# A change to a kernel

A Trainium2 kernel in raw Bass. Each change is traced through the code before it is run; then its result is given, and at the end why.

## The inputs

The reference program's inputs, by name, type and shape:

~~~text
L0_attn_x: float32 [16, 256, 128]
L0_attn_norm_w: float32 [128]
L0_attn_Win: float32 [128, 256]
L0_attn_b_in: float32 [256]
L0_attn_conv_w: float32 [256, 1, 4]
L0_attn_conv_b: float32 [256]
L0_attn_A: float32 [256, 16, 16]
L0_attn_Bm: float32 [256, 16, 1]
L0_attn_Cm: float32 [256, 1, 16]
L0_attn_Wout: float32 [256, 128]
L0_attn_b_out: float32 [128]
L0_ffn_router_w: float32 [128, 64]
L0_ffn_shared_gate_w: float32 [128, 64]
L0_ffn_shared_up_w: float32 [128, 64]
L0_ffn_shared_down_w: float32 [64, 128]
L0_ffn_expert_gate_k: float32 [64, 128, 64]
L0_ffn_expert_up_k: float32 [64, 128, 64]
L0_ffn_expert_down_k: float32 [64, 64, 128]
L1_attn_W_charge: float32 [1, 128]
L1_attn_b_charge: float32 [1]
L1_attn_W_shell: float32 [64, 128]
L1_attn_b_shell: float32 [64]
L1_attn_omega: float32 [32, 64]
L1_attn_rff_bias: float32 [32]
L1_attn_W_combine: float32 [64, 320]
L1_attn_W_v: float32 [128, 128]
L1_attn_b_v: float32 [128]
L1_attn_W_out: float32 [128, 128]
L1_attn_b_out: float32 [128]
L1_attn_log_temp: float32 []
L1_ffn_router_w: float32 [8, 128]
L1_ffn_w1: float32 [128, 1024]
L1_ffn_w2: float32 [1024, 128]
L2_attn_Wq: float32 [128, 128]
L2_attn_Wk: float32 [128, 128]
L2_attn_Wv: float32 [128, 128]
L2_attn_Wp: float32 [128, 128]
L2_attn_bp: float32 [128]
L2_attn_conv_w: float32 [128, 3]
L2_attn_conv_b: float32 [128]
L2_ffn_W1: float32 [4, 128, 512]
L2_ffn_b1: float32 [4, 512]
L2_ffn_W2: float32 [4, 512, 128]
L2_ffn_b2: float32 [4, 128]
L2_ffn_Wu: float32 [128, 1]
L2_ffn_bu: float32 [1]
L3_attn_Wk: float32 [128, 128]
L3_attn_Wv: float32 [128, 128]
L3_attn_Wr: float32 [128, 128]
L3_attn_Wo: float32 [128, 128]
L3_attn_time_decay: float32 [128]
L3_attn_time_first: float32 [128]
L3_attn_mix_k: float32 [1, 1, 128]
L3_attn_mix_v: float32 [1, 1, 128]
L3_attn_mix_r: float32 [1, 1, 128]
L3_ffn_Wg: float32 [8, 128, 128]
L3_ffn_Wu: float32 [8, 128, 128]
L3_ffn_Wd: float32 [8, 128, 128]
L3_ffn_Wr: float32 [128, 8]
L3_ffn_temperature: float32 [1]
~~~

## The kernel

This version passes the check below. Parts that the changes do not touch are left out, as marked.

~~~python
from contextlib import ExitStack
import concourse.bass as bass
from concourse import mybir
F32 = mybir.dt.float32
F32R = mybir.dt.float32r
BF16 = mybir.dt.bfloat16
ALU = mybir.AluOpType
ACT = mybir.ActivationFunctionType
AX_X = mybir.AxisListType.X
P = 128
BATCH, SEQ, D = 16, 256, 128
TOKENS = BATCH * SEQ
TILES = TOKENS // P
GROUP = 512
GROUPS = TOKENS // GROUP
# ... lines 16 to 21 left out
class Chip:
    def __init__(self, nc, io, stack):
        self.nc, self.io, self.stack = nc, io, stack
        self.spent = []
    def sb(self, name, shape, dt=F32, stack=None):
        return (stack or self.stack).enter_context(self.nc.sbuf_tensor(name, shape, dt))
# ... lines 28 to 31 left out
    def at(self, name, shape, dt, offset):
        return self.nc.alloc_sbuf_tensor_at(name, shape, dt, offset=offset)
    def sem(self, name, stack=None):
        if stack is None:
            return self.stack.enter_context(self.nc.semaphore(name))
        handle = self.nc.alloc_semaphore(name=name)
        stack.callback(self.spent.append, handle)
        return handle
# ... lines 40 to 43 left out
def share(k):
# ... lines 45 to 57 left out
    k.yT = k.sb("y_features", [P, GROUP])
# ... lines 59 to 63 left out
    k.ypsum = k.ps("ypsum")
    k.turn = k.ps("turn")
    k.consts_done = k.sem("consts_done")
    k.loads = [k.sem(f"load{i}") for i in range(9)]
# ... lines 68 to 92 left out
        self.kind, self.e, self.index = kind, experts, index
        self.logits = 1 if kind == "steps" else experts
class Chain:
    def __init__(self, eng, sem, base):
        self.eng, self.sem, self.base, self.n = eng, sem, base, 0
    def then(self, instruction):
        self.n += 1
        instruction.then_inc(self.sem, 1)
        self.eng.wait_ge(self.sem, self.base + self.n)
ROUTE_LINKS = {1: 8, 2: 3, 3: 21}
def share_routes(k):
    k.mask_rows = {kind: k.nc.dram_tensor(f"mask_rows_{kind}", (e, TOKENS), F32, kind="Internal").ap()
                   for kind, e in (("top8", 64), ("top2", 8), ("steps", 4), ("zone", 8))}
    k.mask_out = [k.sem(f"mask_out{g}") for g in range(GROUPS)]
# ... lines 107 to 109 left out
    k.masks_done = k.sem("masks_done")
    k.tables_done = k.sem("tables_done")
    k.tables_link = k.sem("tables_link")
    k.params_in = k.sem("params_in")
    k.params_done = k.sem("params_done")
def build_tables(k, block):
    @block.gpsimd
    def _(pool):
        link = Chain(pool, k.tables_link, 0)
        link.then(pool.memset(k.lower[:, :, :], 1.0))
        link.then(pool.affine_select(out=k.lower[:, :, :], in_=k.lower[:, :, :], compare_op=ALU.is_gt,
                                     fill=0.0, base=0, pattern=[[1, 8], [-1, 8]], channel_multiplier=0))
# ... lines 122 to 130 left out
class Moe:
    def __init__(self, name, kind, chunks, route, unit, sources, shared=None, load=None):
        self.name, self.kind, self.chunks, self.route = name, kind, chunks, route
# ... lines 134 to 142 left out
        self.before = k.load_count[:self.slots]
# ... lines 144 to 147 left out
    def wait_load(self, eng, c):
        load = self.load_of(c)
        slot = load % self.slots
        eng.wait_ge(self.loaded[slot], self.before[slot] + 16 * len(self.sources) * (load // self.slots + 1))
# ... lines 152 to 160 left out
    def load_one(self, sp, load):
        at, slot = load * self.step, load % self.slots
        here = slot * self.step
        for i, src in enumerate(self.sources):
            experts, chunks = src.shape[1], self.chunks
            out = self.raw[:, i, here:here + self.step, :]
            if at < chunks:
                src = src[:, at * experts // chunks:(at + self.step) * experts // chunks, :]
            else:
                src = self.shared[i]
                out = self.raw[0:64, i, here, :] if i == 2 else self.raw[:, i, here, 0:64]
            sp.dma_start(out, src).then_inc(self.loaded[slot], 16)
    def pieces(self, c):
        at = c % (self.slots * self.step)
        if self.shared and c == self.all - 1:
            return [(self.raw[:, 0:2, at, 0:64], self.hi[:, 0:2, c, 0:64], self.lo[:, 0:2, c, 0:64]),
                    (self.raw[0:64, 2, at, :], self.hi[0:64, 2, c, :], self.lo[0:64, 2, c, :])]
        return [(self.raw[:, :, at, :], self.hi[:, :, c, :], self.lo[:, :, c, :])]
def share_params(k):
    k.later_rows = {l: k.nc.dram_tensor(f"later_consts{l}_rows", (P, CONSTS[l]), F32, kind="Internal").ap() for l in (2, 3)}
    k.later_out = k.sem("later_out")
# ... lines 182 to 188 stand in the diff
    k.router_parts = (router_hi, router_lo)
    k.router_hi = {kind: router_hi[:, at:at + P] for kind, at in first.items()}
    k.router_lo = {kind: router_lo[:, at:at + P] for kind, at in first.items()}
def load_params(k, block, early):
    io, (router_hi, router_lo) = k.io, k.router_parts
    router = k.sb("router_raw", [P, router_hi.shape[1]], F32, early)
    temp = k.sb("temp", [P, 1], F32, early)
    @block.sync
    def _(sp):
        n = 0
        with k.nc.allow_non_contiguous_dma(reason="a few columns of parameters"):
            for out, src in (
                (router[:, 0:64], io["L0_ffn_router_w"]),
                (router[:, 64:72], io["L1_ffn_router_w"].rearrange("e d -> d e")),
                (router[:, 72:73], io["L2_ffn_Wu"]),
                (router[:, 73:81], io["L3_ffn_Wr"]),
# ... lines 205 to 211 stand in the diff
        k.params_total = n
        sp.wait_ge(k.params_in, n)
    @block.vector
    def _(dve):
        link = Chain(dve, k.params_done, 0)
# ... lines 217 to 221 left out
ROUTES = {"ffn0": Route("top8", 64, 0), "ffn1": Route("top2", 8, 1),
          "ffn2": Route("steps", 4, 2), "ffn3": Route("zone", 8, 3)}
# ... lines 224 to 239 left out
def events(k, stage, names, stack):
    return {n: k.sem(f"{stage}_{n}", stack) for n in names.split()}
# ... lines 242 to 244 left out
CONSTS = {l: 12 * P + sum(n for _, n in PLAIN[l]) for l in (2, 3)}
# ... lines 246 to 248 left out
    at = 0
# ... lines 250 to 262 left out
class Prepare:
    def __init__(self, k, stack):
        io, a = k.io, k.a
        self.k, self.raw, self.loads = k, {}, []
        sb = lambda name, shape, dt=F32: k.sb(f"prep_{name}", shape, dt, stack)
# ... lines 268 to 270 left out
        self.sb = sb
# ... lines 272 to 298 left out
        self.dist = sb("dist", [P, 384])
        self.distant = sb("distant", [P, 384])
        self.bank = [k.ps(f"prep{i}", stack=stack) for i in range(2)]
        self.ev = events(k, "prep", "in tables act turned copied rest small taken pe2 whole hi kept temp", stack)
# ... lines 303 to 312 left out
        self.raw[name] = self.sb(f"raw_{name}", shape)
        self.loads.append((self.raw[name][:, :], src))
    def part(self, i):
        return self.bank[i // 4 % 2][:, (i % 4) * P:(i % 4 + 1) * P]
    def load_some(self, eng, half):
        k = self.k
        with k.nc.allow_non_contiguous_dma(reason="a few columns of parameters"):
            for t, src in self.loads[:self.squares][half::2]:
                eng.dma_start(t, src).then_inc(k.params_in, 16)
            for t, src in self.loads[self.squares:][half::2]:
                eng.dma_start(t, src).then_inc(self.ev["in"], 16)
# ... lines 324 to 329 left out
        k, ev = self.k, self.ev
# ... lines 331 to 336 left out
        k, ev, bank, raw = self.k, self.ev, self.bank, self.raw
# ... lines 338 to 348 left out
        k, ev, raw = self.k, self.ev, self.raw
# ... lines 350 to 355 left out
        ev, raw, a = self.ev, self.raw, self.k.a
# ... lines 357 to 363 left out
    def take(self, act, i):
        ev, raw, a = self.ev, self.raw, self.k.a
        name, out = self.turns[i]
        if out is not None:
            act.activation(out, self.part(i), ACT.Copy).then_inc(ev["copied"], 1)
        else:
# ... lines 370 to 372 left out
            act.activation(a[f"old_{m}"][0][:, :], self.part(i), ACT.Copy, scale=self.rest[m][:, 0:1]).then_inc(ev["copied"], 1)
    def take_others(self, act):
        ev, raw, a, bank = self.ev, self.raw, self.k.a, self.bank
# ... lines 376 to 389 left out
        ev, raw, a, out = self.ev, self.raw, self.k.a, self.bank[0]
# ... lines 391 to 398 left out
        ev, raw, a = self.ev, self.raw, self.k.a
# ... lines 400 to 407 left out
    def fill(self, dve):
        ev, raw, a = self.ev, self.raw, self.k.a
# ... lines 410 to 416 left out
        ev, raw, a = self.ev, self.raw, self.k.a
# ... lines 418 to 424 left out
    def tables(self, pool):
        a, dist = self.k.a, self.dist
# ... lines 427 to 444 left out
        ev = self.ev
# ... lines 446 to 449 left out
def send_masks(k, sp, r):
    rows = k.mask_rows[r.kind]
    for g in range(GROUPS):
        sp.wait_ge(k.masks_done, r.index * GROUPS + g + 1)
        sp.dma_start(rows[:, g * GROUP:(g + 1) * GROUP], k.weights_t[0:r.e, g * GROUP:(g + 1) * GROUP])\
          .then_inc(k.mask_out[g], 16)
class Bank:
    def __init__(self, psum):
        self.psum, self.sem, self.value = psum, None, 0
    def claim(self, pe):
        if self.sem is not None:
            pe.wait_ge(self.sem, self.value)
        return self.psum
    def until(self, sem, value):
        self.sem, self.value = sem, value
class Host:
    def __init__(self, moe, index, first):
        self.moe, self.index, self.first = moe, index, first
        self.kind, self.chunks = moe.kind, moe.all
        self.gated = moe.kind == "gated"
        self.n_down = len(moe.sources) - 1
        self.end = first + GROUPS * self.chunks
        self.shared = moe.shared is not None
        self.direct = index > 0
    def at(self, g, c):
        return self.first + g * self.chunks + c
    def masked(self, c):
        return not (self.shared and c == self.chunks - 1)
    def mask_of(self, c):
        return c * self.moe.masks // self.moe.chunks
class Plan:
    def __init__(self, moes):
        self.hosts, self.chunk, self.counted, self.up = [], [], [], []
        for i, moe in enumerate(moes):
            host = Host(moe, i, len(self.chunk))
            self.hosts.append(host)
            for g in range(GROUPS):
                for c in range(host.chunks):
                    self.chunk.append((host, g, c))
                    self.counted.append((self.counted[-1] if self.counted else 0) + host.gated)
                    self.up.append((self.up[-1] if self.up else 0) + host.gated)
# ... lines 491 to 497 stand in the diff
                    counts[m % MASK_RING] += 16 * host.moe.per_row
                    self.masks.append([key, at, at, counts[m % MASK_RING]])
                self.masks[self.mask_no[key]][2] = at
        order = sorted(self.steps("pe"), key=lambda s: s[0])
        turns = [s for s in order if s[1] == "y_turn"]
        self.turn = {s[2:]: n for n, s in enumerate(turns)}
        self.norm = {s: n for n, s in enumerate(s[2:] for s in turns if s[2:4] != ("moe", 3))}
        self.route = {s[3:]: n for n, s in enumerate(s for s in order if s[1] == "affinities")}
        self.links, total = {}, 0
        for key in self.route:
            self.links[key] = total
            total += ROUTE_LINKS[key[0]]
        self.fill = {s[2:]: n for n, s in enumerate(s for s in self.steps("act") if s[1] == "y")}
        for engine in ("pe", "act", "dve", "pool"):
# ... lines 512 to 521 left out
    def place(self, kind, l, g, off):
        host = self.hosts[l if kind == "moe" else l - 1]
        if (kind, l) in (('moe', 0), ('att', 1)):
# ... lines 525 to 527 left out
        at = host.first + (g + 1) * host.chunks + off + shift
        edge = self.hosts[1].first + 11
        if (kind, l) == ("att", 1) and at >= edge:
            if off < 44:
                return edge + (at - edge) * 0.62 + (6.2 if g == 7 else 0)
            post = self.hosts[1].first + (17, 33)[g - 6]
            return post + off - 44 if off <= 52 else post + 12 + (off - 54) * 0.85
        return at
    def steps(self, engine):
        out = []
        for l in range(4):
            for g in range(GROUPS):
                out += [(self.place("moe", l, g, off), name, "moe", l, g) for off, name in MOE_STEPS[engine]
# ... lines 541 to 546 stand in the diff
                    out.append((first + c * every + (engine == "dve"), "split", "moe", l, c))
        if engine == "act":
            out += [(self.hosts[1].first + 11, "consts", "att", 2, 0), (self.hosts[1].first + 60, "consts", "att", 3, 0)]
        return sorted(out, key=lambda s: s[0])
MASK_RING, A_RING, DOWN_LAG, MASK_AHEAD = 5, 4, 3, 5
B_RING, DIRECT_LAG = 8, 5
NORM_STEPS = ("y_turn", "x_turn", "normalize", "hi", "add", "moments", "lo", "rstd")
ROUTE_STEPS = ("affinities", "weights", "choose")
# ... lines 555 to 588 left out
def flow(k, io, first_at):
# ... lines 590 to 594 left out
    plan = Plan((k.ffn0, ffn1(io), ffn2(io), ffn3(io)))
    hosts = plan.hosts
    s = hosts[0].moe
    C = s.all
    with ExitStack() as st:
        sb = lambda name, shape, dt=F32: k.sb(f"flow_{name}", shape, dt, st)
        sb("room", [P, ROOM])
        hi_at = k.spot()
# ... lines 603 to 606 left out
        for h, first in ((1, 0), (2, 8), (3, 24)):
# ... lines 608 to 614 left out
        sb("first", [P, 2, GROUP])
# ... lines 616 to 632 left out
        shell, square = (k.at(f"flow_{n}", [P, GROUP], F32, first_2_at + 2048 * i) for i, n in enumerate(("shell", "square")))
# ... lines 634 to 641 left out
        aff, sel, w, rank = (sb(n, [P, GT, E]) for n in ("affinity", "selected", "weights", "rank"))
# ... lines 643 to 645 left out
        consts2 = k.at("flow_consts2", [P, CONSTS[2]], F32R, third_hi)
# ... lines 647 to 657 left out
        consts3 = k.at("flow_consts3", [P, CONSTS[3]], F32R, first_at)
        raw3 = k.at("flow_raw_consts3", [P, CONSTS[3]], F32, first_at)
        carve(a, 3, consts3, raw3)
        args = k.at("flow_at3_args", [P, 4, GROUP], F32, raw_at)
        spot = raw_at + 8192
        peak, num, den = (k.at(f"flow_at3_{n}", [P, GB, SEQ + 1], F32, spot + 2080 * i) for i, n in enumerate(("peak", "num", "den")))
        most = k.at("flow_at3_most", [P, GB, SEQ], F32, spot + 3 * 2080)
        zone = k.at("flow_zone_parts", [P, 4, GT, 8], F32, spot + 3 * 2080 + 2048)
        assert spot + 3 * 2080 + 2048 + 768 <= second_at + 7168
# ... lines 667 to 673 stand in the diff
        before, after = peak[:, :, 0:SEQ], peak[:, :, 1:SEQ + 1]
        G = [Bank(k.ps(f"flow_G{i}", stack=st)) for i in range(2)]
        U = [Bank(k.ps(f"flow_U{i}", stack=st)) for i in range(2)]
# ... lines 677 to 693 stand in the diff
            for g in range(GROUPS):
                eng.wait_ge(k.mask_out[g], 16)
            eng.wait_ge(k.later_out, 32)
# ... lines 697 to 702 stand in the diff
            h, g, c = plan.chunk[at]
            m = plan.mask_no[h.index, g, h.mask_of(c)]
            if plan.masks[m][1] == at:
                eng.wait_ge(mask_in[m % MASK_RING], plan.masks[m][3])
# ... lines 707 to 712 stand in the diff
            return T if kind == "moe" or l == 1 else (B0, B1)[l - 2]
        def route_of(l):
            return s.route if l == 0 else hosts[l].moe.route
        def xn_tile(t, g, j, back=0):
            at = (g * GB + j // 2) * PADDED + 1 + j % 2 * P - back
# ... lines 718 to 722 left out
        with nc.Block() as block:
            @block.tensor
            def _(pe):
                def y_turn(kind, l, g):
# ... lines 727 to 730 left out
                    elif (kind, l) == ("att", 3):
# ... lines 732 to 735 left out
                        last.then_inc(ev["y_turned"], 1)
                    else:
                        pe.wait_ge(ev["y"], plan.fill[kind, l, g] + 1)
# ... lines 739 to 741 left out
                        last.then_inc(ev["y_turned"], 1)
# ... lines 743 to 802 left out
                def logits(g):
# ... lines 804 to 820 left out
                def attend_1(g, bank):
# ... lines 822 to 829 left out
                    last.then_inc(ev["y_turned"], 1)
                def affinities(l, g):
# ... lines 832 to 838 left out
                    last.then_inc(ev["logits"], 1)
                    T.until(ev["aff"], n + 1)
                def weights(l, g):
                    n = plan.route[l, g]
                    bank = B0 if l == 3 else T
                    pe.wait_ge(ev["parts"], n + 1)
# ... lines 845 to 847 left out
                    last.then_inc(ev["parts_turned"], 1)
                    bank.until(k.masks_done, GROUPS + n + 1)
                def project_2(g):
                    view = lo_hi(k, g)
                    pe.wait_ge(ev["lo"], plan.norm["moe", 1, g] + 1)
                    pe.wait_ge(ev["rounded2"], 1)
# ... lines 854 to 892 left out
                def output_2(g):
                    pe.wait_ge(ev["att_done"], g + 1)
                    pe.matmul(B1.psum[:, :], a["wp_t"], att[:, :], start=False, stop=True).then_inc(ev["y_ready"], 1)
                    B1.until(ev["y"], plan.fill["att", 2, g] + 1)
                def project_3(g):
                    view = lo_hi(k, g)
                    pe.wait_ge(ev["lo"], plan.norm["moe", 2, g] + 1)
                    pe.wait_ge(ev["rounded3"], 1)
# ... lines 901 to 917 left out
                def gate_up(at):
# ... lines 919 to 928 left out
                    out = gate.claim(pe)
                    mm3(pe, out[:, :], h.moe.hi[:, 0, c, :], h.moe.lo[:, 0, c, :], xh, xl).then_inc(ev["g_done"], 1)
                    if h.direct:
                        gate.until(ev["r_done"], at + 1)
                    else:
                        gate.until(ev["t_done"], plan.counted[at])
                    if h.gated:
                        up = U[at % 2]
# ... lines 937 to 945 stand in the diff
                        pe.wait_ge(ev["ahi_done"], at + 1)
                        pe.wait_ge(ev["alo_done"], at + 1)
# ... lines 948 to 956 stand in the diff
                        return
                    mm3(pe, k.ypsum[:, :], h.moe.hi[:, h.n_down, c, :], h.moe.lo[:, h.n_down, c, :], ahi[i][:, :], alo[i][:, :],
                        start=(c == 0), stop=(c == h.chunks - 1)).then_inc(ev["down_done"], 1)
                def step(name, kind, l, g):
                    if name == "y_turn":
                        y_turn(kind, l, g)
                    elif name == "x_turn":
                        x_turn(kind, l, g)
                    elif name == "affinities":
                        affinities(l, g)
                    elif name == "weights":
# ... lines 968 to 970 left out
                steps = plan.steps("pe")
# ... lines 972 to 980 left out
            def _(act):
                copy = lambda out, src: act.activation(out, src, ACT.Copy)
# ... lines 983 to 985 left out
                        last = copy(hi, raw)
                    last.then_inc(ev["hi_split"], 1)
                def split(h, c):
                    moe = hosts[h].moe
                    act.wait_ge(ev[f"in{h}"], 16 * len(moe.sources))
# ... lines 991 to 996 stand in the diff
                        act.wait_ge(ev["y_turned"], plan.turn[last] + 1)
                    if kind == "moe":
                        act.wait_ge(ev["down_done"], hosts[l].at(g, 0) + hosts[l].chunks)
                        copy(k.yT[:, :], k.ypsum[:, :]).then_inc(ev["y"], 1)
                    else:
                        act.wait_ge(ev["y_ready"], g + 1)
                        act.activation(k.yT[:, :], B1.psum[:, :], ACT.Identity, bias=a["wp_bias"]).then_inc(ev["y"], 1)
# ... lines 1004 to 1012 left out
                def hi(kind, l, g):
                    act.wait_ge(ev["xn_turned"], plan.norm[kind, l, g] + 1)
                    copy(lo_hi(k, g)(k.xh), by_batch(turn_bank(kind, l).psum[:, :])).then_inc(ev["hi"], 1)
# ... lines 1016 to 1020 left out
                def value_rows(g):
                    if g == 0:
                        act.wait_ge(ev["lo_split"], C)
# ... lines 1024 to 1030 left out
                def values_1(g):
                    act.wait_ge(ev["v_turned"], g + 1)
                    copy(V[:, :, :], B1.psum[:, :].rearrange("p (j d) -> p j d", j=GT)).then_inc(ev["v_done"], 1)
# ... lines 1034 to 1036 left out
                def fourier(g):
                    act.wait_ge(ev["phis_turned"], g + 1)
                    copy(phisT[0:64, :], B0.psum[0:64, :]).then_inc(ev["phisT_done"], 1)
                def combine(g, half):
                    for j in (2 * half, 2 * half + 1):
                        act.wait_ge(ev["z_psum"], g * GT + j + 1)
                        copy(Z[:, j, :], (B0 if j % 2 else B1).psum[:, 0:320]).then_inc(ev["z_copied"], 1)
                def features_1(g):
                    act.wait_ge(ev["phi_turned"], g + 1)
                    copy(phiT[0:64, :], B1.psum[0:64, :]).then_inc(ev["phiT_done"], 1)
# ... lines 1047 to 1053 left out
                def turned(g):
                    for b, bank in enumerate((B0, B1)):
                        act.wait_ge(ev["p_turned"], g * GB + b + 1)
                        copy(PT[:, b, :], bank.psum[:, 0:384]).then_inc(ev["pT_done"], 1)
                def affinities(l, g):
                    n = plan.route[l, g]
                    e = route_of(l).logits
                    act.wait_ge(ev["logits"], n + 1)
                    if n:
                        act.wait_ge(ev["parts"], n)
                    kw = {2: {"bias": k.bu[:, 0:1]}, 3: {"scale": k.inv_temp[:, 0:1]}}.get(l, {})
                    act.activation(aff[:, :, 0:e], k.turn[:, 0:GT * E].rearrange("p (j e) -> p j e", j=GT)[:, :, 0:e],
                                   ACT.Sigmoid, **kw).then_inc(ev["aff"], 1)
                def distances(g):
                    act.wait_ge(ev["dist"], g + 1)
                    act.activation(exps[:, 0, :, :], zone[:, 0, :, :], ACT.Exp, scale=-1.0 / 0.1)
                    act.activation(exps[:, 1, :, :], zone[:, 0, :, :], ACT.Exp, scale=-1.0 / 0.3).then_inc(ev["zexp"], 1)
                def weights(l, g):
                    n = plan.route[l, g]
                    act.wait_ge(ev["parts_turned"], n + 1)
# ... lines 1074 to 1076 left out
                    copy(rows[0:route_of(l).e, :], (B0 if l == 3 else T).psum[0:route_of(l).e, :]).then_inc(k.masks_done, 1)
                def exponentials_2(g):
                    for i, (ex, bank, x) in enumerate(((exk, B3, "k"), (exq, B2, "q"))):
# ... lines 1080 to 1082 left out
                        act.activation(ex[:, :], bank.psum[:, :], ACT.Relu, scale=-1.0).then_inc(ev["low_done"], 1)
# ... lines 1084 to 1086 left out
                    act.activation(vT2[:, :], B1.psum[:, :], ACT.Copy).then_inc(ev["vT2_done"], 1)
                def copies(g):
                    act.wait_ge(ev["k2_turned"], g + 1)
                    act.wait_ge(ev["k2_done"], g + 1)
                    copy(kt[:, :, :], B2.psum[:, :].rearrange("p (j d) -> p j d", j=GT)).then_inc(ev["k2_copied"], 1)
                    act.wait_ge(ev["v2_turned"], g + 1)
                    act.wait_ge(ev["q2_done"], g + 1)
                    copy(vt[:, :, :], B3.psum[:, :].rearrange("p (j d) -> p j d", j=GT)).then_inc(ev["v2_copied"], 1)
                def values_3(g):
# ... lines 1096 to 1098 left out
                    copy(vs[:, :], B1.psum[:, :]).then_inc(ev["v3_copied"], 1)
# ... lines 1100 to 1106 left out
                def consts(l):
                    act.wait_ge(ev[f"consts{l}"], 16)
                    copy((consts2, consts3)[l - 2][:, 0:12 * P], (raw2, raw3)[l - 2][:, 0:12 * P]).then_inc(ev[f"rounded{l}"], 1)
# ... lines 1110 to 1116 left out
                def activate(at):
# ... lines 1118 to 1120 left out
                    if h.direct:
# ... lines 1122 to 1124 left out
                        act.activation(b_tile(at)[:, :], gate, how, **kw).then_inc(ev["r_done"], 1)
                    elif not h.masked(c):
                        act.wait_ge(ev["down_done"], at - A_RING + 1)
                        act.activation(acts[at % A_RING][:, :], gate, ACT.Silu).then_inc(ev["r_done"], 1)
                    else:
                        act.activation(gate, gate, ACT.Silu).then_inc(ev["r_done"], 1)
                def squared(at):
                    act.wait_ge(ev["r_done"], at + 1)
                    act.activation(b_tile(at)[:, :], b_tile(at)[:, :], ACT.Square).then_inc(ev["square"], 1)
                def rounded(at):
                    i = at % A_RING
                    act.wait_ge(ev["a_done"], at + 1)
                    if at >= A_RING:
                        act.wait_ge(ev["down_done"], at - A_RING + 1)
# ... lines 1139 to 1159 left out
                steps = plan.steps("act")
# ... lines 1161 to 1172 left out
            def _(dve):
# ... lines 1174 to 1184 left out
                def add(kind, l, g):
                    n = plan.turn[kind, l, g]
                    x = k.x[:, g * GT:(g + 1) * GT, :]
                    dve.wait_ge(ev["y_turned"], n + 1)
# ... lines 1189 to 1197 left out
                def moments(kind, l, g):
                    n = plan.norm[kind, l, g]
                    dve.wait_ge(ev["stats"], n + 1)
                    if n:
                        dve.wait_ge(ev["shift"], n)
                    dve.memset(k.tick_norm[:, :], 0.0)
# ... lines 1204 to 1209 stand in the diff
                    dve.tensor_tensor(view(k.xl), by_batch(turn_bank(kind, l).psum[:, :]), view(k.xh).bitcast(F32), ALU.subtract)\
                       .then_inc(ev["lo"], 1)
                def lengths(g):
                    dve.wait_ge(ev["proj_done"], g + 1)
                    dve.tensor_scalar(r2[:, :], B0.psum[:, 132:136], 1e-24, None, ALU.max).then_inc(ev["r2_done"], 1)
                def angles_0(g):
# ... lines 1216 to 1218 left out
                    proj = B0.psum[:, 0:132].rearrange("p (j e) -> p j e", j=GT)[:, :, 0:32]
# ... lines 1220 to 1281 left out
                def choose_top2(g, first):
                    n = plan.route[1, g]
                    if first:
                        dve.wait_ge(ev["aff"], n + 1)
# ... lines 1286 to 1290 left out
                    if n:
                        dve.wait_ge(ev["parts_turned"], n)
                    scaled(link, w[:, :, :], sel[:, :, :], small[:, 0, :], 1e-20, ALU.add).then_inc(ev["parts"], 1)
                    assert link.n == ROUTE_LINKS[1]
                def choose_steps(g, first):
# ... lines 1296 to 1299 left out
                    dve.wait_ge(ev["aff"], n + 1)
# ... lines 1301 to 1310 left out
                    if n:
                        dve.wait_ge(ev["parts_turned"], n)
                    dve.tensor_reduce(w[:, :, 0:4], pick[:, :, :, :], AX_X, ALU.add).then_inc(ev["parts"], 1)
                    assert link.n == ROUTE_LINKS[2]
                def choose_zone(g, first):
# ... lines 1316 to 1319 left out
                    if first:
                        dve.wait_ge(ev["aff"], n + 1)
# ... lines 1322 to 1325 left out
                        dve.scalar_tensor_tensor(out=zone[:, 0, :, :], in0=zone[:, 1, :, :], scalar=-1.0,
                                                 in1=zone[:, 1, :, :], op0=ALU.mult, op1=ALU.max).then_inc(ev["dist"], 1)
                        return
                    link.n = 3
                    dve.wait_ge(ev["zexp"], g + 1)
# ... lines 1331 to 1334 left out
                    if n:
                        dve.wait_ge(ev["parts_turned"], n)
# ... lines 1337 to 1341 left out
                    scaled(link, w[:, :, :], sel[:, :, :], small[:, 3, :], 1e-8, ALU.max).then_inc(ev["parts"], 1)
# ... lines 1343 to 1358 left out
                def divide_2(g):
# ... lines 1360 to 1363 left out
                    dve.tensor_tensor(att[:, :], B3.psum[:, :], att[:, :], ALU.mult).then_inc(ev["att_done"], 1)
# ... lines 1365 to 1385 left out
                def receptance(g):
                    dve.wait_ge(ev["r3_psum"], g + 1)
                    dve.tensor_scalar(rneg[:, :], B1.psum[:, :], -1.0, 80.0, ALU.mult, ALU.min).then_inc(ev["rneg_done"], 1)
# ... lines 1389 to 1409 left out
                def quotient_1(g):
# ... lines 1411 to 1413 left out
                    if g:
                        dve.wait_ge(ev["y_turned"], plan.turn["att", 3, g - 1] + 1)
# ... lines 1416 to 1425 left out
                def scale(at):
# ... lines 1427 to 1430 left out
                    dve.wait_ge(ev["r_done"], at + 1)
                    if h.direct:
                        dve.tensor_tensor(out, out, weight, ALU.mult).then_inc(ev["t_done"], 1)
                    elif h.masked(c):
                        if at >= A_RING:
                            dve.wait_ge(ev["down_done"], at - A_RING + 1)
                        dve.tensor_tensor(out, G[at % 2].psum[:, :], weight, ALU.mult).then_inc(ev["t_done"], 1)
                    else:
                        dve.memset(k.tick[:, :], 0.0).then_inc(ev["t_done"], 1)
                    if h.masked(c):
                        dve.wait_ge(ev["t_done"], plan.counted[at])
                    dve.wait_ge(ev["u_done"], plan.up[at])
                    dve.tensor_tensor(out, U[at % 2].psum[:, :], out, ALU.mult).then_inc(ev["a_done"], 1)
                def step(name, kind, l, g):
                    if name == "split":
                        split(l, g)
                    elif name == "add":
                        add(kind, l, g)
                    elif name == "moments":
# ... lines 1450 to 1455 stand in the diff
                split_first(0)
                split_first(1)
                steps = plan.steps("dve")
                for at in range(plan.end + 16):
                    if at + 2 < C:
                        split_first(at + 2)
                    while steps and steps[0][0] < at + 1:
                        step(*steps.pop(0)[1:])
                    if at < plan.end and plan.chunk[at][0].gated:
                        scale(at)
            @block.gpsimd
            def _(pool):
# ... lines 1468 to 1511 left out
                def rest(at):
                    i = at % A_RING
                    pool.wait_ge(ev["ahi_done"], at + 1)
                    pool.tensor_tensor(alo[i][:, :], acts[i][:, :], ahi[i][:, :].bitcast(F32), ALU.subtract)\
# ... lines 1516 to 1525 stand in the diff
                    while steps and steps[0][0] < at + 1:
                        _, name, kind, l, g = steps.pop(0)
                        if name == "rstd":
                            rstd(kind, l, g)
                        else:
# ... lines 1531 to 1537 stand in the diff
                def load_mask(m):
                    (h, g, e), _, _, _ = plan.masks[m]
                    moe = hosts[h].moe
                    sp.wait_ge(k.mask_out[g], 16 * (h + 1))
                    if m >= MASK_RING:
                        used = plan.masks[m - MASK_RING][2]
                        if plan.chunk[used][0].gated:
# ... lines 1545 to 1548 left out
                    for i in range(moe.per_row):
                        src = bass.AP(k.mask_rows[route_of(h).kind].tensor, (moe.per_row * e + i) * TOKENS + g * GROUP,
                                      [[0, each], [1, GROUP]])
                        sp.dma_start(mask[i * each:(i + 1) * each, m % MASK_RING, :], src).then_inc(mask_in[m % MASK_RING], 16)
                def rows_out(l, g):
                    n = plan.route[l, g]
                    r = route_of(l)
                    sp.wait_ge(k.masks_done, GROUPS + n + 1)
                    sp.dma_start(k.mask_rows[r.kind][:, g * GROUP:(g + 1) * GROUP], rows[0:r.e, :]).then_inc(k.mask_out[g], 16)
                def store(g):
                    sp.wait_ge(ev["x_done"], plan.turn["moe", 3, g] + 1)
                    out = io["out"].rearrange("(t p) d -> p t d", p=P)
                    sp.dma_start(out[:, g * GT:(g + 1) * GT, :], k.x[:, g * GT:(g + 1) * GT, :]).then_inc(ev["stored"], 16)
                def load_weights(h, freed):
                    moe = hosts[h].moe
                    sp.wait_ge(ev["down_done"], freed)
                    for i, src in enumerate(moe.sources):
                        sp.dma_start(moe.raw[:, i, :, :], src).then_inc(ev[f"in{h}"], 16)
                def load_consts(l, out):
                    if l == 2:
                        sp.wait_ge(ev["down_done"], hosts[0].end)
# ... lines 1570 to 1582 stand in the diff
                            load_mask(m)
                s.load(sp, ev["lo_split"], after)
                todo = [(m[1] - MASK_AHEAD, load_mask, (i,)) for i, m in enumerate(plan.masks) if i >= 2 * s.load_of(C - 1)]
                todo += [(pos, rows_out, (l, g)) for pos, name, _, l, g in plan.steps("sp") if name == "rows"]
                todo += [(pos, store, (g,)) for pos, name, _, l, g in plan.steps("sp") if name == "store" and l == 3]
                last = hosts[0].at(GROUPS - 1, 0)
# ... lines 1589 to 1595 stand in the diff
                for g in range(GROUPS):
                    sp.wait_ge(k.mask_out[g], 64)
CH, ST = 256, 16
CT = CH // P
PACK = P // ST
PACKS = CH // PACK
CHUNK = 32
CHUNKS = SEQ // CHUNK
QUAD = P // CHUNK
UNITS = CH // QUAD
# ... lines 1606 to 1628 left out
class Scan:
    def __init__(self, k, st, wout, b_out, turned):
        nc = k.nc
        self.wout, self.b_out, self.turned = wout, b_out, turned
        sb = lambda name, shape, dt=F32: k.sb(f"ssm_{name}", shape, dt, st)
        self.bias = sb("bias", [P, TAPS, CH])
        self.mask8, self.mask4 = sb("mask8", [P, PACK]), sb("mask4", [P, QUAD])
        self.first = sb("first", [P, CHUNKS])
        self.before = [sb(f"before_{x}", [P, TAPS - 1, P], F32R) for x in ("hi", "lo")]
        self.A = sb("A", [P, PACKS, P + CHUNK])
        self.AT = sb("AT", [P, PACKS, P + CHUNK])
        early, self.mix = sb("early", [P, 8192]), sb("mix", [P, 8192])
# ... lines 1641 to 1653 left out
        self.power, self.square = (early[:, 4096 * i:4096 * (i + 1)].rearrange("p (g m) -> p g m", m=P) for i in range(2))
        self.middle = early[:, 0:PACKS * 48].rearrange("p (g m) -> p g m", m=48)
        self.Y = [k.at(f"ssm_Y{i}", [P, P, CHUNK], F32, k.x_at[i]) for i in range(2)]
        self.T0c = k.at("ssm_toeplitz", [P, UNITS, CHUNK], F32, k.x_at[1])
        self.kernel = [k.xn[0:PACK, :, :].rearrange("p a d -> p (a d)"), k.yT[0:PACK, :]]
        self.rows = nc.dram_tensor("scratch_kernels", (CH, 2 * CHUNK), F32, kind="Internal").ap()
        self.turn = k.turn
        self.wide = [k.ps(f"ssm_bank{i}", (P, 1024), stack=st) for i in range(3)]
        self.bank = [self.wide[i // 2][:, 512 * (i % 2):512 * (i % 2 + 1)] for i in range(6)]
        self.ev = events(k, "ssm", "a_in a_zero ac_in ac_mul ac_done lc_done bc_in par_in masks bc_turned bc_copied at_turned at_copied squared "
                         "t_copied a_copied k_psum k_copied k_zero zero_out k_out "
                         "shifted stats aggr pool scale_done h_done turned hi lo win_link win_done first bias_done u_psum u_done "
                         "e_dve e_pool g_turned g_copied ut_turned u2_done v_psum v_done h_zero state_psum state_act state_dve f_done "
                         "t0_in t0_done near_psum y_near y_psum y_done yt_turned yc_act yc_dve", st)
    def carve(self, t):
        at = 0
# ... lines 1670 to 1703 left out
def scan_loads(k, s, block):
    io, nc, ev = k.io, k.nc, s.ev
# ... lines 1706 to 1708 left out
    def _(sp):
# ... lines 1710 to 1714 left out
        for i, name in enumerate(("L0_attn_Bm", "L0_attn_Cm")):
            src = bass.AP(io[name].tensor, 0, [[P, PACKS], [1, P]])
            sp.dma_start(s.bc[0:PACKS, i, :], src).then_inc(ev["bc_in"], 16)
        src = io["L0_attn_x"].rearrange("b (h p) d -> p (b h) d", p=P)
        for g in range(GROUPS):
            sp.dma_start(k.x[:, g * GT:(g + 1) * GT, :], src[:, g * GT:(g + 1) * GT, :]).then_inc(k.loads[g], 16)
# ... lines 1721 to 1744 left out
        for c in range(QUAD):
            src = bass.AP(s.rows.tensor, c * 2 * CHUNK + 1, [[1, CHUNK], [QUAD * 2 * CHUNK, UNITS], [1, CHUNK]])
            sp.dma_start(s.T0c[CHUNK * c:CHUNK * (c + 1), :, :], src).then_inc(ev["t0_in"], 16)
def scan_tensor(k, s, block):
    ev, bank, A, AT = s.ev, s.bank, s.A, s.AT
    turn = [k.turn, k.ypsum]
    @block.tensor
    def _(pe):
# ... lines 1753 to 1801 left out
        pe.wait_ge(ev["lo"], GROUPS)
# ... lines 1803 to 1897 left out
        def two_chunks(i):
            rounds.wait_evicted(pe, ev, rounds.number["square", i])
# ... lines 1900 to 1962 left out
        for key in order:
# ... lines 1964 to 1969 left out
def finish_y(s, eng, copy, name, parity):
    for r in range(parity, 16, 2):
        t, first = r // 8, r % 8 * 4
        eng.wait_ge(s.ev["yt_turned"], r + 1)
# ... lines 1974 to 1976 left out
def scan_scalar(k, s, block):
    ev, bank, A, AT = s.ev, s.bank, s.A, s.AT
    @block.scalar
    def _(act):
        copy = lambda out, src: act.activation(out, src, ACT.Copy)
        act.dma_start(s.compact, k.io["L0_attn_A"].rearrange("(g c) r s -> (c r) g s", c=PACK)).then_inc(ev["ac_in"], 16)
        for c in range(PACK):
            src = bass.AP(k.io["L0_attn_Cm"].tensor, ST * c, [[0, ST], [ST * PACK, PACKS], [1, ST]])
# ... lines 1985 to 2053 left out
def scan_vector(k, s, block):
    ev, bank, A, AT = s.ev, s.bank, s.A, s.AT
    turn = [k.turn, k.ypsum]
# ... lines 2057 to 2149 left out
        for kind, i in rounds.order:
# ... lines 2151 to 2176 left out
    ev, A = s.ev, s.A
# ... lines 2178 to 2239 left out
def project(k, s, route):
    nc = k.nc
    E = route.e
    with ExitStack() as st:
        sb = lambda name, shape, dt=F32: k.sb(f"proj_{name}", shape, dt, st)
        k.weights_t = sb("weights_experts", [E, TOKENS])
        aff, marked, sel, w = (sb(n, [P, GT, E]) for n in ("affinity", "best_marked", "selected", "weights"))
# ... lines 2247 to 2251 left out
        logits, turned = k.ps("proj_logits", stack=st), k.ps("proj_turned", stack=st)
        ev = events(k, "proj", "pads out x stats moments var rstd product shift xn xn_turned hi lo logits aff top link parts parts_turned", st)
# ... lines 2254 to 2259 left out
        k.ffn0.raw = k.at("flow_raw", [P, 3, 4, P], F32, k.raw_at)
# ... lines 2261 to 2266 left out
        with nc.Block() as block:
            @block.tensor
            def _(pe):
# ... lines 2270 to 2278 left out
                def turn(g):
# ... lines 2280 to 2339 left out
            def _(dve):
# ... lines 2341 to 2362 left out
                def choose(g):
# ... lines 2364 to 2432 left out
    arrays, io = {}, {}
# ... lines 2434 to 2437 left out
        io[name] = nc.dram_tensor(f"in_{name}", a.shape, mybir.dt.from_np(a.dtype), kind="ExternalInput").ap()
# ... lines 2439 to 2442 left out
~~~

## The check

Each version is built for the chip and then run in the instruction-level simulator with its race detector on. The run must end, and the outputs must be finite and agree with the reference within bounds. A version can fail by a data race, a semaphore race, a deadlock, NaN or inf, wrong values, a read of memory that it has not written, or a refusal by the build. The simulator fills memory that was never written with NaN and refuses most reads of bytes that still belong to an earlier tile. The race detector takes semaphore waits and drains, with what follows from them, as order. Queue order serves between TensorE's matmuls and transposes, except in the row-tile case below; on another engine it does not order a compute instruction's write after an earlier compute instruction's read, whatever the distance. It also counts as data races, when nothing orders them, two engines on one PSUM bank and 32-partition quadrant, reads included; two matmuls from different row tiles of one tiling mode into one bank and quadrant; and two Pool instructions in which different Q7 cores both read or both write the same 16 partitions, the cores being counted from each operand's start partition. A wait on an engine's compute instruction covers its earlier compute instructions. Most reads of SBUF or PSUM bytes last written under another tensor's name are refused, padding included.

## Change 1, to the kernel above

~~~diff
--- before.py
+++ after.py
@@ -182,7 +182,7 @@
     k.inv_temp = k.sb("inv_temp", [P, 1])
     k.bu = k.sb("bu", [P, 1])
     k.b1 = k.sb("ffn2_b1", [P, 16])
-    k.b2 = k.sb("ffn2_b2", [4, P])
+    k.b2 = k.sb("ffn2_b2", [P, 4])
     first = {"top8": 0, "top2": 64, "steps": 72, "zone": 73}
     k.router_used, width = 81, 73 + P + 1
     router_hi, router_lo = k.sb("router_hi", [P, width], F32R), k.sb("router_lo", [P, width], F32R)
@@ -205,7 +205,7 @@
                 (temp[:, :], io["L3_ffn_temperature"].partition_broadcast(P)),
                 (k.bu[:, :], io["L2_ffn_bu"].partition_broadcast(P)),
                 (k.b1[:, :], io["L2_ffn_b1"].rearrange("e (c p) -> p (e c)", p=P)),
-                (k.b2[:, :], io["L2_ffn_b2"]),
+                (k.b2[:, :], io["L2_ffn_b2"].rearrange("e d -> d e")),
             ):
                 sp.dma_start(out, src).then_inc(k.params_in, 16)
                 n += 16
@@ -491,7 +491,7 @@
         self.end = len(self.chunk)
         self.masks, self.mask_no, counts = [], {}, [0] * MASK_RING
         for at, (host, g, c) in enumerate(self.chunk):
-            if host.masked(c):
+            if host.masked(c) and host.kind != "relu":
                 key = (host.index, g, host.mask_of(c))
                 if key not in self.mask_no:
                     m = self.mask_no[key] = len(self.masks)
@@ -541,6 +541,8 @@
                         if l < 3 or name in LAST_STEPS]
                 if l:
                     out += [(self.place("att", l, g, off), name, "att", l, g) for off, name in ATT_STEPS[l][engine]]
+                if l == 2 and engine == "dve":
+                    out += [(self.hosts[2].at(g, 4 * e + 3) + DIRECT_LAG + 1, "expert", "moe", g, e) for e in range(4)]
         for l, first, every in SPLIT_AT:
             for c in range(self.hosts[l].chunks):
                 if engine in ("act", "dve"):
@@ -667,7 +669,8 @@
         early = [at + 2048 * i + 33 * 512 * j for at in (hi_at, lo_at) for j in range(2) for i in range(2)]
         rneg, sv, ov, out3, vs = (k.at(f"flow_at3_{n}", [P, GROUP], F32, early[i])
                                   for i, n in enumerate(("rneg", "sv", "ov", "out", "values")))
-        b2_rows = [k.at(f"flow_b2_rows{i}", [4, GROUP], F32, early[5 + i]) for i in range(2)]
+        mask2 = k.at("flow_step_masks", [P, 4, GROUP], F32, hi_at + (C + 8) * P * 4)
+        mixed, part = (k.at(f"flow_{n}", [P, GROUP], F32, early[5 + i]) for i, n in enumerate(("experts_sum", "expert_part")))
         pair3 = k.at("flow_zone_pairs", [P, 2, GT, 64], F32, early[7])
         exps = k.at("flow_zone_exps", [P, 2, GT, 8], F32, spot + 3 * 2080 + 2048 + 512)
         o2 = most
@@ -677,17 +680,19 @@
         B0, B1 = (Bank(k.ps(f"flow_side{i}", stack=st)) for i in range(2))
         B2, B3 = U
         T = Bank(k.turn)
+        Y = Bank(k.ypsum)
         ev = events(k, "flow", "padded hi_split lo_split g_done u_done r_done square weighted t_done a_done ahi_done alo_done down_done "
                     "y y_ready y_turned x_done stats moments var rstd product shift xn xn_turned hi lo minus stored "
                     "shell_psum v_psum shell_done vT_done proj_done v_turned r2_done r_len_done q_done v_done proj_used ang_link "
                     "ang_done phis_done phis_turned phisT_done z_psum z_copied phi_link phi_done phi_turned phiT_done "
                     "logits_psum l_copied l_link top_done exp_done p_link p_done p_turned pT_done "
-                    "logits aff choose dist zexp parts parts_turned b2_in0 b2_in1 in1 in2 in3 consts2 consts3 rounded2 rounded3 "
+                    "logits aff choose dist zexp parts parts_turned expert summed in1 in2 in3 consts2 consts3 rounded2 rounded3 "
                     "q2_psum k2_psum v2_psum low_done kq_exp q2_done k2_done vT2_done k2_turned v2_turned k2_copied v2_copied "
                     "kv_psum kv_done num_psum att_done link2 "
                     "k3_psum v3_psum r3_psum zeros most_done args_done e1_done exps_done rneg_done rexp_done v3_copied "
                     "sv_done num_done o1_done out_done link3 pool3", st)
         mask_in = [k.sem(f"flow_mask_in{i}", st) for i in range(MASK_RING)]
+        mask2_in = [k.sem(f"flow_step_mask_in{e}", st) for e in range(4)]
         split_of = {0: 0, 1: C, 2: C + 8, 3: C + 24}
         first = hosts[1].first
         def rows_gone(eng):
@@ -697,6 +702,8 @@
         def wait_filled(eng, at):
             if plan.chunk[at][0].gated:
                 eng.wait_ge(ev["a_done"], plan.up[at])
+            elif plan.chunk[at][0].kind == "relu":
+                eng.wait_ge(ev["r_done"], at + 1)
             else:
                 eng.wait_ge(ev["weighted"], at - first + 1)
         def mask_of(eng, at):
@@ -707,6 +714,8 @@
             return mask[:, m % MASK_RING, :]
         def wait_slot(eng, at):
             eng.wait_ge(ev["down_done"], at - B_RING + 1 if at >= first + B_RING else first - A_RING + at % A_RING + 1)
+        def expert_bank(g, e):
+            return B3 if g and e % 2 else Y
         def b_tile(at):
             return B[(at - first) % B_RING]
         def turn_bank(kind, l):
@@ -937,9 +946,23 @@
                         out = up.claim(pe)
                         mm3(pe, out[:, :], h.moe.hi[:, 1, c, :], h.moe.lo[:, 1, c, :], xh, xl).then_inc(ev["u_done"], 1)
                         up.until(ev["a_done"], plan.up[at])
+                def down_expert(at):
+                    h, g, c = plan.chunk[at]
+                    e = h.mask_of(c)
+                    wait_filled(pe, at)
+                    bank = expert_bank(g, e)
+                    if c == 0 and g == 0:
+                        pe.wait_ge(ev["y"], plan.fill["moe", 1, GROUPS - 1] + 1)
+                    out = bank.claim(pe) if c % 4 == 0 else bank.psum
+                    pe.matmul(out[:, :], h.moe.raw[:, h.n_down, c, :], b_tile(at)[:, :],
+                              start=(c % 4 == 0), stop=(c % 4 == 3)).then_inc(ev["down_done"], 1)
+                    bank.until(ev["expert"], 4 * g + e + 1)
                 def down(at):
                     h, g, c = plan.chunk[at]
                     i = at % A_RING
+                    if h.kind == "relu":
+                        down_expert(at)
+                        return
                     if h.direct:
                         wait_filled(pe, at)
                     else:
@@ -948,9 +971,6 @@
                     if c == 0 and at:
                         before, bg, _ = plan.chunk[at - 1]
                         pe.wait_ge(ev["y"], plan.fill["moe", before.index, bg] + 1)
-                    if h.kind == "relu" and c == h.chunks - 2:
-                        pe.wait_ge(ev[f"b2_in{g % 2}"], 16 * (g // 2 + 1))
-                        pe.matmul(k.ypsum[:, :], k.b2[:, :], b2_rows[g % 2][:, :], start=False, stop=False)
                     if h.direct:
                         pe.matmul(k.ypsum[:, :], h.moe.raw[:, h.n_down, c, :], b_tile(at)[:, :],
                                   start=(c == 0), stop=(c == h.chunks - 1)).then_inc(ev["down_done"], 1)
@@ -991,6 +1011,8 @@
                     n = len(moe.sources) - 1
                     copy(moe.hi[:, 0:n, c, :], moe.raw[:, 0:n, c, :]).then_inc(ev["hi_split"], 1)
                 def y(kind, l, g):
+                    if (kind, l) == ("moe", 2):
+                        return
                     n = plan.fill[kind, l, g]
                     if n:
                         last = [key for key, m in plan.fill.items() if m == n - 1][0]
@@ -1204,6 +1226,27 @@
                     for j in range(GT):
                         last = dve.bn_aggr(k.moments[:, j, :], k.stats[:, j, :])
                     last.then_inc(ev["moments"], 1)
+                def expert(g, e):
+                    dve.wait_ge(ev["down_done"], hosts[2].at(g, 4 * e + 3) + 1)
+                    dve.wait_ge(mask2_in[e], 16 * (g + 1))
+                    if e > 1:
+                        dve.wait_ge(ev["summed"], 2 * g + e - 1)
+                    elif g:
+                        dve.wait_ge(ev["y"], plan.fill["moe", 2, g - 1] + 1)
+                    dve.scalar_tensor_tensor(out=(part if e else mixed)[:, :], in0=expert_bank(g, e).psum[:, :],
+                                             scalar=k.b2[:, e:e + 1], in1=mask2[:, e, :], op0=ALU.add, op1=ALU.mult)\
+                       .then_inc(ev["expert"], 1)
+                    if e == 0:
+                        return
+                    dve.wait_ge(ev["expert"], 4 * g + e + 1)
+                    if e < 3:
+                        dve.tensor_tensor(mixed[:, :], mixed[:, :], part[:, :], ALU.add).then_inc(ev["summed"], 1)
+                        return
+                    dve.wait_ge(ev["summed"], 2 * g + 2)
+                    n = plan.fill["moe", 2, g]
+                    last = [key for key, m in plan.fill.items() if m == n - 1][0]
+                    dve.wait_ge(ev["y_turned"], plan.turn[last] + 1)
+                    dve.tensor_tensor(k.yT[:, :], mixed[:, :], part[:, :], ALU.add).then_inc(ev["y"], 1)
                 def lo(kind, l, g):
                     view = lo_hi(k, g)
                     dve.wait_ge(ev["hi"], plan.norm[kind, l, g] + 1)
@@ -1450,6 +1493,8 @@
                         moments(kind, l, g)
                     elif name == "lo":
                         lo(kind, l, g)
+                    elif name == "expert":
+                        expert(l, g)
                     else:
                         side[l][name](g)
                 rows_gone(dve)
@@ -1516,10 +1561,7 @@
                         .then_inc(ev["alo_done"], 1)
                 def weighted(at):
                     weight = mask_of(pool, at)
-                    if plan.chunk[at][0].kind == "relu":
-                        pool.wait_ge(ev["r_done"], at + 1)
-                    else:
-                        pool.wait_ge(ev["square"], at - first + 1)
+                    pool.wait_ge(ev["square"], at - first + 1)
                     pool.tensor_tensor(b_tile(at)[:, :], b_tile(at)[:, :], weight, ALU.mult).then_inc(ev["weighted"], 1)
                 steps = plan.steps("pool")
                 for at in range(plan.end + 16):
@@ -1531,7 +1573,7 @@
                             side[l][name](g)
                     if at and at - 1 < first:
                         rest(at - 1)
-                    elif at and at - 1 < hosts[2].end:
+                    elif at and at - 1 < hosts[1].end:
                         weighted(at - 1)
             @block.sync
             def _(sp):
@@ -1570,13 +1612,11 @@
                     else:
                         sp.wait_ge(k.masks_done, GROUPS + plan.route[1, GROUPS - 1] + 1)
                     sp.dma_start(out[:, :], k.later_rows[l]).then_inc(ev[f"consts{l}"], 16)
-                def load_b2(g):
+                def load_step_mask(g, e):
                     sp.wait_ge(k.mask_out[g], 16 * 3)
-                    if g >= 2:
-                        sp.wait_ge(ev["down_done"], hosts[2].at(g - 1, 0))
-                    else:
-                        sp.wait_ge(ev["down_done"], hosts[1].end)
-                    sp.dma_start(b2_rows[g % 2][:, :], k.mask_rows["steps"][:, g * GROUP:(g + 1) * GROUP]).then_inc(ev[f"b2_in{g % 2}"], 16)
+                    sp.wait_ge(ev["expert"], 4 * (g - 1) + e + 1) if g else sp.wait_ge(ev["down_done"], hosts[0].end)
+                    src = bass.AP(k.mask_rows["steps"].tensor, e * TOKENS + g * GROUP, [[0, P], [1, GROUP]])
+                    sp.dma_start(mask2[:, e, :], src).then_inc(mask2_in[e], 16)
                 def after(load):
                     for m in (2 * load - 2, 2 * load - 1):
                         if 0 <= m < C - 1:
@@ -1589,7 +1629,7 @@
                 todo += [(last + 12, load_weights, (1, last + 8)), (last + 28, load_weights, (2, last + 24)),
                          (hosts[0].end + 4, load_weights, (3, hosts[0].end)), (hosts[0].end + 5, load_consts, (2, raw2)),
                          (hosts[1].first + 50, load_consts, (3, raw3))]
-                todo += [(hosts[2].at(g, 6), load_b2, (g,)) for g in range(GROUPS)]
+                todo += [(hosts[2].at(g, 4 * e), load_step_mask, (g, e)) for g in range(GROUPS) for e in range(4)]
                 for _, do, arguments in sorted(todo, key=lambda t: t[0]):
                     do(*arguments)
                 sp.wait_ge(ev["stored"], 16 * GROUPS)
~~~

### Trace

1. The diff, in order.
 - `k.b2` becomes `[P, 4]`, loaded through `rearrange("e d -> d e")`.
 - `Plan.masks` no longer counts relu chunks.
 - `steps("dve")` gains 32 `expert` steps at `at(g, 4e+3) + DIRECT_LAG + 1`.
 - `b2_rows` goes; `mask2` (8192 B per partition at `hi_at + (C+8)*512`), `mixed` and `part` come.
 - Bank object `Y` over `k.ypsum`; events `expert`, `summed`; four `mask2_in`.
 - `wait_filled` waits on `r_done` for relu. `expert_bank` picks `B3` or `Y`.
 - `down_expert` replaces the relu path of `down`, and the b2 matmul goes.
 - Scalar `y` returns for ("moe", 2). Vector `expert` takes over and increments `ev["y"]`.
 - `weighted` stops at `hosts[1].end`. `load_b2` becomes `load_step_mask`.

2. `k.b2`. The out shape `[128, 4]` matches the rearranged source, one more 16 on `params_in` as before. `scalar=k.b2[:, e:e+1]` is a fp32 `[P,1]` operand, in0 is PSUM, in1 is SBUF: one PSUM tensor input, which the Trainium skill's PSUM page allows. Legal.

3. Spaces. `early` uses `33 * 512 * j`, so C = 33 and one source plane is 33 chunks of 512 B. `mask2` starts at chunk 41 and covers 16 chunks, 41 to 56, within the second plane. Host 2 splits only `n = len(moe.sources) - 1` sources, presumably plane 0 at chunk 8, but the carving lines are left out. `mixed` and `part` use the same 2048 B slots that `b2_rows` reserved. Before the first writes, the loads wait `down_done >= hosts[0].end`, and expert (0,0) waits for a host 2 down, which follows every host 1 down. Nothing printed contradicts this.

4. Mask loads. For g = 0, e = 0: waits `mask_out[0] >= 48` and host 0's end, then +16 on `mask2_in[0]`. For g = 1, e = 2: waits `expert >= 3`, the read by expert(0,2). For g = 7, e = 3: waits `expert >= 28`, the read by expert(6,3). Vector waits `16*(g+1)`, and one DMA is in flight per semaphore. Closed.

5. Vector arithmetic of expert, g = 1. e = 0 writes `mixed` after `y` of g = 0. e = 1 writes `part`; the same y wait covers the previous read of `part`. It then waits `expert >= 6` and adds, giving `summed` 3. e = 2 waits `summed >= 3`, writes `part`, waits `expert >= 7`, giving 4. e = 3 waits `summed >= 4`, writes `part`, waits `expert >= 8` and `summed >= 4`, then adds into `yT`. Every read after write and write after read has its wait.

6. Can `ev["y"]` now be met by two engines' increments? Each fill, scalar or vector, waits `y_turned` for the previous fill's turn, and that turn waits for the previous `y` value. Fills therefore alternate with turns in one chain. PE's first down of host 3 waits `y` for moe 2, g = 7, which comes after all vector reads of `ypsum`. Closed.

7. Removed product on Pool. `wait_filled` for relu waits `r_done >= at + 1`, the scalar write of `b_tile(at)`. The weight is applied after the down matmul instead, and sum over experts of w_e * (W_e a + b2_e) equals the old result. Pool's `weighted` covers only host 1 now, and no relu key is looked up.

8. Banks within host 2. g = 0 keeps to `Y`: chunk 4 claims after `expert >= 1`, which needs only chunks 0 to 3. That leaves `B3` to attention 2, group 7, which runs in this stretch. g = 1, e = 1: `B3.claim` takes the last release, then chunks 4 to 7 accumulate. Each chunk sets `bank.until(expert, 4g+e+1)`, so from chunk 4 on any claim of B3 waits for an expert that needs chunk 7. Does another user claim B3 inside such a span? Attention 3's claims are left out. Host 2 is relu and not gated, so its own `gate_up` takes no U bank.

9. The same question at the host 2 to host 3 edge. `B2, B3 = U`, so B3 is U[1]. Host 1 uses `square`, host 2 is relu, and `scale` has an `h.direct` branch run only for gated chunks, so host 3 is the gated direct host. `gate_up` does `up = U[at % 2]`, `out = up.claim(pe)`. Host sizes: 8*33 = 264, then 64, then 8*16 = 128, so hosts[3].first = F = 456, even. Odd chunks of host 3 use B3.

10. Hand run on PE. The down of chunk `at` trails its gate_up by DIRECT_LAG = 5; the loop is left out, but the name and the expert placement `+ DIRECT_LAG + 1` fit that. Group 7, e = 3 is chunks 12 to 15, global 452 to 455, with downs at iterations 457 to 460. `expert_bank(7, 3)` is B3.
 - Iteration 457, gate_up first: gate_up(457) claims B3 on `expert >= 30`, writes, and sets until `a_done`. Then down(452) claims B3 after that a_done, starts its sum and sets until `(expert, 32)`.
 - Iteration 458: gate_up uses U[0]; down(453) follows.
 - Iteration 459: gate_up(459) uses U[1] = B3. `claim` emits `pe.wait_ge(expert, 32)`.
 - Vector emits the 32nd `expert` increment only after `down_done >= hosts[2].at(7, 15) + 1 = 456`, which needs down(455), in iteration 460 on the same PE queue, behind that wait.

11. Does the order within an iteration save it? With down before gate_up, down(452) sets until 32 and gate_up(457) meets the same wait one round earlier. A smaller lag of 2 to 4 also puts an odd gate_up between the downs of 452 and 455. The wait value is fixed when the Python runs, so no timing changes it.

12. Vector closes a second ring: expert(7,3) is placed at 455 + 6 = 461, after `scale(459)`, which waits `u_done` for the up matmul PE has not issued.

13. Weighing. Masks, sums, yT hand-over and weights close. The B3 claim at the start of host 3 waits for an expert whose own down matmuls stand behind it in PE's program, on every schedule. Everything before it runs, so the forecast is that the run stops there with PE, vector and then the rest waiting. What remains uncertain is the unprinted PE loop.

Verdict before the run: it deadlocks (chance of passing: 7 in 100).

### Result

The version deadlocked.

~~~text
DeadlockException: Deadlock detected!
simulate(): machine quiescent with 21 timeline(s) still parked — deadlock:
  Core 0: DVE waits for PE, PE waits for DVE.
  Core 0: DVE is stuck at I-19403 (TensorTensor, kernel.py:1486): flow_u_d
~~~

## Trying a fix

Steps 9, 10 and 12 found this fault. Line 1486 is the last `tensor_tensor` of `scale`, whose cut `flow_u_d` is `u_done`; PE waits for DVE at the B3 claim on `expert >= 32`. Sum (7,3) must therefore avoid B3, while (7,1), chunks 444 to 447, may keep it.

~~~diff
--- before.py
+++ after.py
@@ -716,5 +716,5 @@
             eng.wait_ge(ev["down_done"], at - B_RING + 1 if at >= first + B_RING else first - A_RING + at % A_RING + 1)
         def expert_bank(g, e):
-            return B3 if g and e % 2 else Y
+            return B3 if g and e % 2 and (g, e) != (GROUPS - 1, 3) else Y
         def b_tile(at):
             return B[(at - first) % B_RING]
~~~

Sum (7,3) now claims `Y` on `expert >= 31`, released by expert(7,2) at place 457, which needs only downs through 451. The B3 claim of gate_up(457) needs `expert >= 30`, and later ones need `a_done`. Vector reads through the same function, and host 3's first down already waits for the last `y`. The remaining risk is in what the deadlock hid: host 3's left-out steps and the final values. Chance of passing: 85 in 100.

The patched version passed the check.

The pass confirms that sum (7,3) in `Y` closes the ring, and that nothing it hid in host 3 or the final values fails this check; the patched version was not run on a chip. The patch cures the fault. It gives up the alternation of banks for that one sum: down(452) claims `Y` after vector's read of sum (7,2).

## Why change 1 failed

A claim must not wait for a release that needs work queued behind it on the same engine. The rule comes from the code's own semaphores, and the deadlock bears it out. Before the change the relu downs summed in `k.ypsum` alone, so no claim of `U[1]` waited for the release of a host 2 sum. A chip would hang too: the Trainium skill's page on debugging hangs names unsatisfiable semaphore waits as a cause.

The trace in hindsight. The forecast was right, by the real cause. Steps 9 and 10 decided it, and step 12 named the vector side that the message shows.

Step 11 is false in one case: "A smaller lag of 2 to 4 also puts an odd gate_up between the downs of 452 and 455". With lag 2 and down first, down(455) precedes gate_up(457). `DIRECT_LAG` is 5, so nothing hangs on it.

Steps 3, 8 and 10 leaned on left-out lines: carving, attention's claims and the tensor loop's order. The first result settles the loop doubt only as far as a hang occurs. The patched version shows that the check has no objection to the masks, the sums and the `yT` hand-over.

To carry over. When a change lends an accumulation bank that another phase also claims, run the phase edge by hand in the issuing engine's program order. Check that no claim waits for a release that needs a matmul queued behind it, counting the lag of the downs.
